# A change to a kernel

A Trainium2 kernel in raw Bass. Each change is traced through the code before it is run; then its result is given, and at the end why.

## The inputs

The reference program's inputs, by name, type and shape:

~~~text
x: float32 [4, 32, 32, 768]
L0_conv_Wqkv: float32 [768, 2304]
L0_conv_Wproj: float32 [768, 768]
L0_conv_bproj: float32 [768]
L0_conv_rel_pos_h: float32 [63, 64]
L0_conv_rel_pos_w: float32 [63, 64]
L1_conv_qkv_w: float32 [768, 2304]
L1_conv_qkv_b: float32 [2304]
L1_conv_proj_w: float32 [768, 768]
L1_conv_proj_b: float32 [768]
L1_conv_rel_pos_h: float32 [95, 64]
L1_conv_rel_pos_w: float32 [95, 64]
~~~

## The kernel

This version passes the check below. Parts that the changes do not touch are left out, as marked.

~~~python
from contextlib import ExitStack
import concourse.bass as bass
from concourse import mybir
F32 = mybir.dt.float32
F32R = mybir.dt.float32r
ALU = mybir.AluOpType
ACT = mybir.ActivationFunctionType
AX_X = mybir.AxisListType.X
P = 128
LAYERS, B, HW, C = 2, 4, 32, 768
S = HW * HW
HEADS, HD = 12, 64
PAIRS = HEADS // 2
CT = C // P
TT = S // P
GROUPS = 32
HALF = 512
WC = 256
QKV_CHUNKS, PROJ_CHUNKS = 3 * C // WC, C // WC
CHUNKS = QKV_CHUNKS + PROJ_CHUNKS
OFFS = 2 * HW - 1
SCALE = HD ** -0.5
EPS = 1e-5
STEPS = 8
# ... lines 25 to 31 stand in the diff
    with ExitStack() as ctx:
        def sb(name, shape, dt=F32):
            return ctx.enter_context(nc.sbuf_tensor(name, shape, dt))
        def sem(name):
            return ctx.enter_context(nc.semaphore(name))
        sums_dram = nc.dram_tensor("sums_scratch", (LAYERS * B, HEADS, S), F32, kind="Internal").ap()
        recips_dram = nc.dram_tensor("recips_scratch", (LAYERS * B, HEADS, S), F32, kind="Internal").ap()
        qa = [sb("q_even", [P, CT, S]), sb("q_odd", [P, CT, S])]
        xT = qa[0]
        attn = qa[0]
        k32 = sb("k32", [P, CT, S])
        recip = k32
        v32 = sb("v32", [P, TT, C])
        resid = v32
# ... lines 46 to 48 left out
        xin = qa[1][:, :, :].rearrange("p m s -> p (m s)").rearrange("p (t c) -> p t c", t=TT)
        sumrow = sb("sumrow", [P, S])
        codes = sb("codes", [P, S])
# ... lines 52 to 59 left out
        gstat = sb("gstat", [GROUPS, 4])
        cmean = sb("cmean", [P, CT])
        crstd = sb("crstd", [P, CT])
        dev = sb("dev", [P, CT])
# ... lines 64 to 70 stand in the diff
                  sumrow[:, :].rearrange("p (a n) -> p a n", n=P)]
        def windows(e, kind, first, count):
            base = tab[own[e], kind, first:first + 1]
            return bass.AP(tensor=base.tensor, offset=base.offset, ap=[list(base.ap[0]), [1, count], [1, HW]])
        R = sb("R", [P, 18 * S], F32R)
        def rtile(i):
            return R[:, i * S:(i + 1) * S]
        Qh, Kh, Ql, Q3, K3 = ([rtile(7 * e + i) for e in range(2)] for i in range(5))
        V1, V0 = ([rtile(7 * e + i).rearrange("p (t m) -> p t m", t=TT) for e in range(2)] for i in (5, 6))
        Ph = [rtile(14), rtile(15)]
        Pl = [rtile(16), rtile(17)]
        xh = [rtile(3 + 2 * k) for k in range(CT)]
        xl = [rtile(4 + 2 * k) for k in range(CT)]
        def wsplit(slot, low):
            o = (0 if slot else 15 * S) + low * CT * WC
            return R[:, o:o + CT * WC].rearrange("p (k n) -> p k n", k=CT)
        own = [slice(0, HD), slice(HD, P)]
        other = [slice(HD, P), slice(0, HD)]
        first_other = [HD, 0]
        ps = ctx.enter_context(nc.psum_tensor("ps", [P, 8, HALF], F32))
        def D(i):
            return ps[:, 2 * i:2 * i + 2, :].rearrange("p a n -> p (a n)")
# ... lines 93 to 95 left out
        x_loaded = sem("x_loaded")
        resid_loaded = sem("resid_loaded")
        copied = sem("copied")
        w_loaded = [sem("w_loaded0"), sem("w_loaded1")]
        primed = sem("primed")
        gate = sem("gate")
# ... lines 102 to 110 left out
        xn_ready = sem("xn_ready")
        xh_ready = sem("xh_ready")
        xs_ready = sem("xs_ready")
        wh_ready = sem("wh_ready")
        ws_ready = sem("ws_ready")
# ... lines 116 to 118 left out
        rel_done = sem("rel_done")
        rel_act = sem("rel_act")
# ... lines 121 to 127 stand in the diff
        low_ready = sem("low_ready")
        v1_ready = sem("v1_ready")
        v0_ready = sem("v0_ready")
        max_done = sem("max_done")
        max_taken = sem("max_taken")
        row_done = sem("row_done")
        row_ready = sem("row_ready")
        sc_done = sem("sc_done")
        probs_ready = sem("probs_ready")
        lo_ready = sem("lo_ready")
        pv_done = sem("pv_done")
        out_taken = sem("out_taken")
        sum_taken = sem("sum_taken")
        sum_stored = [sem("sum_stored0"), sem("sum_stored1")]
        rs_loaded = sem("rs_loaded")
        rs_ready = sem("rs_ready")
        rs_stored = sem("rs_stored")
# ... lines 145 to 151 stand in the diff
        stored = sem("stored")
        block = ctx.enter_context(nc.Block())
        def rel_out(op, ps, dst, r, base, on_act):
# ... lines 155 to 165 left out
        def _(sp):
# ... lines 167 to 178 left out
            with sp.Fori(0, LAYERS * B) as lb:
# ... lines 180 to 190 left out
                with sp.Fori(0, PAIRS - 1) as p:
                    for e in range(2):
                        sp.wait_ge(sum_taken, 2 * (2 * (PAIRS * lb + p) + e) + 4)
                        sp.sem_inc(gate, 1)
# ... lines 195 to 227 stand in the diff
            sp.sem_inc(gate, 1)
        @block.tensor
        def _(pe):
            def three(out, a, b, first, last):
# ... lines 232 to 264 stand in the diff
                pe.matmul(ps[0:TT, 4, 0:P], nmax[:, e, :], idt[:, :], start=True, stop=True).then_inc(row_done, 1)
            def scores(e, n, u, s, i, guarded=True):
                if i == 0 and u == 0:
                    pe.wait_ge(low_ready, 2 * (n + 1))
# ... lines 269 to 298 left out
            def pair(g, last_pair):
                for t in range(2 * STEPS):
# ... lines 301 to 304 left out
                    for what in ORDER[u]:
# ... lines 306 to 313 left out
                        elif what == "R":
                            max_row(1 - e, n + 1)
                        else:
# ... lines 317 to 325 stand in the diff
                    last = pe.transpose(D(2 + c % 2)[:, t * P:(t + 1) * P], xin[:, t, c * P:(c + 1) * P], idt[:, :])
                last.then_inc(tr_done, 1)
            def group_sums(n, value):
                if value == 0:
# ... lines 330 to 337 left out
            def group_spread(n, value):
                if value == 0:
                    pe.wait_ge(norm_dve, 7 * n + 1)
                else:
                    pe.wait_ge(norm_pool, n + 1)
                for c in range(CT):
                    last = pe.matmul(ps[:, 5 + 2 * value, c:c + 1], membt[:, c, :], gstat[:, 2 * value:2 * value + 1], start=True, stop=True)
# ... lines 345 to 362 stand in the diff
                    qk_tile(m)
                pe.wait_ge(mt_act, CT * (lb + 1))
# ... lines 365 to 367 left out
                for r in range(HW):
# ... lines 369 to 371 left out
                    for i in range(2):
# ... lines 373 to 378 left out
                        M = table.shape[-1]
                        last = pe.matmul(ps[0:M, r % 8, i * CT * HW:(i + 1) * CT * HW].rearrange("p (m w) -> p m w", m=CT),
                                         table, moving, start=True, stop=True)
                    last.then_inc(rel_done, 1)
                pe.wait_ge(rel_act, HW * (lb + 1))
                pe.wait_ge(rel_dve, HW * (lb + 1))
                for m in range(CT, 2 * CT):
# ... lines 386 to 438 stand in the diff
                return act.activation(out, in_, ACT.Copy)
            def w_high(n, j):
                act.wait_ge(w_loaded[j % 2], 16 * (CHUNKS // 2 * n + j // 2 + 1))
                copy(wsplit(j % 2, 0), wraw[:, j % 2, :, :]).then_inc(wh_ready, 1)
            def x_out(n, c):
                act.wait_ge(tr_done, CT * n + c + 1)
                copy(xT[:, c, :], D(2 + c % 2)).then_inc(xt_ready, 1)
# ... lines 446 to 449 left out
            def split_v(e, pr):
                copy(V1[e][:, :, own[e]], v32[:, :, bass.ds(pr * P + e * HD, HD)]).then_inc(v1_ready, 1)
            def exps(u, s):
                act.wait_ge(sc_done, s + 1)
                act.wait_ge(lo_ready, s + 1)
                act.activation(p32[:, u % 2, :], D(u % 2), ACT.Exp).then_inc(probs_ready, 1)
                act.wait_ge(pv_done, s + 1)
                act.activation(Ph[u % 2], D(u % 2), ACT.Exp).then_inc(probs_ready, 1)
            def out_half(e, pr, s, half):
# ... lines 459 to 467 stand in the diff
                    e, u = t // STEPS, t % STEPS
# ... lines 469 to 475 stand in the diff
                        split_v(1 - e, p + e)
                    if u == ROW_AT and not last_pair:
                        act.wait_ge(sc_done, STEPS * (n + 1))
                        key_high(e, p + 1)
# ... lines 480 to 502 stand in the diff
                for e, at_row, at_col in ((0, 64, 96), (1, 0, 32)):
                    for dst, at, first in ((by_row, at_row, 0), (by_col[0], at_col, 0), (by_col[1], at_col, 24)):
                        kind, count = int(dst is not by_row), dst.shape[1]
                        copy(dst[own[e], :, at:at + HW], windows(e, kind, first, count)).then_inc(tab_ready, 1)
# ... lines 507 to 513 left out
                for r in range(HW):
                    act.wait_ge(rel_done, HW * lb + r + 1)
                    rel_out(act.activation, ps, qa[1], r, 0, True).then_inc(rel_act, 1)
# ... lines 517 to 558 stand in the diff
                dve.tensor_tensor(Pl[u % 2], p32[:, u % 2, :], Ph[u % 2], ALU.subtract).then_inc(lo_ready, 1)
            def query_high(e, pr):
                dve.tensor_copy(Qh[e], qa[e][:, bass.ds(pr, 1), :].rearrange("p a s -> p (a s)")).then_inc(qh_ready, 1)
            def row(e, n):
                dve.wait_ge(row_done, n + 1)
                r = first_other[e]
                dve.tensor_tensor(Q3[e][r:r + TT, :].rearrange("p (t q) -> p t q", t=TT),
                                  ps[0:TT, 4:5, 0:P].to_broadcast([TT, TT, P]),
                                  codes[0:TT, :].rearrange("p (t q) -> p t q", t=TT), ALU.mult).then_inc(row_ready, 1)
            def sum_half(e, g, s, half):
                dve.wait_ge(pv_done, s + 3)
                if half == 0:
# ... lines 571 to 595 stand in the diff
                        dve.wait_ge(sc_done, STEPS * (n + 1))
                        query_high(e, p + 1)
                    ahead = 2 if u > ROW_AT else 1
# ... lines 599 to 621 stand in the diff
                    dve.bn_stats(stats[:, c, 6 * half:6 * half + 6], xT[:, c, half * HALF:(half + 1) * HALF]).then_inc(stat_ready, 1)
            def x_aggregate(n):
                dve.wait_ge(stat_ready, 2 * CT * (n + 1))
                dve.sem_inc(gate, 1)
                for c in range(CT):
                    dve.bn_aggr(mv[:, c, :], stats[:, c, :]).then_inc(aggr_ready, 1)
# ... lines 628 to 642 left out
            def normalise(n):
                dve.wait_ge(norm_pe, 4 * n + 4)
                dve.tensor_copy(crstd[:, :], ps[:, 7, 0:CT]).then_inc(norm_dve, 1)
                dve.wait_ge(norm_dve, 7 * (n + 1))
# ... lines 647 to 654 stand in the diff
            for c in range(CT):
                x_stats(0, c)
            x_aggregate(0)
            means_in(0)
# ... lines 659 to 668 stand in the diff
                    if m == 0:
                        dve.wait_ge(xs_ready, CT * (lb + 1))
# ... lines 671 to 676 left out
                for m in range(CT):
                    dve.wait_ge(mt_done, 2 * CT * lb + CT + m + 1)
                    dve.tensor_scalar(k32[:, m, :], D((CT + m) % 4), qkb[:, CT + m:CT + m + 1], SCALE,
# ... lines 680 to 743 stand in the diff
            pool.memset(gstat[:, 3:4], -0.5).then_inc(primed, 1)
            pool.wait_ge(primed, 1)
            def w_low(lb, j):
                pool.wait_ge(wh_ready, CHUNKS * lb + j + 1)
                pool.tensor_tensor(wsplit(j % 2, 1), wraw[:, j % 2, :, :], wsplit(j % 2, 0), ALU.subtract).then_inc(ws_ready, 1)
            def split_qk(e, pr, n, v_tiles=None):
                pool.wait_ge(qh_ready, n + 1)
                pool.tensor_tensor(Ql[e], qa[e][:, bass.ds(pr, 1), :].rearrange("p a s -> p (a s)"), Qh[e],
# ... lines 752 to 758 stand in the diff
                pool.wait_ge(low_ready, 2 * (n + 1))
                pool.sem_inc(gate, 1)
            def split_v(e, pr, n):
                pool.wait_ge(v1_ready, n + 1)
                pool.tensor_tensor(V0[e][:, :, own[e]], v32[:, :, bass.ds(pr * P + e * HD, HD)], V1[e][:, :, own[e]],
                                   ALU.subtract).then_inc(v0_ready, 1)
            def inverse_deviation(n):
                pool.wait_ge(norm_dve, 7 * n + 6)
# ... lines 767 to 797 stand in the diff
           L1_conv_qkv_w, L1_conv_qkv_b, L1_conv_proj_w, L1_conv_proj_b, L1_conv_rel_pos_h, L1_conv_rel_pos_w):
# ... lines 799 to 830 left out
    out = nc.dram_tensor("state", ((LAYERS + 1) * B, S, C), F32, kind="ExternalOutput").ap()
# ... lines 832 to 834 left out
~~~

## The check

Each version is built for the chip and then run in the instruction-level simulator with its race detector on. The run must end, and the outputs must be finite and agree with the reference within bounds. A version can fail by a data race, a semaphore race, a deadlock, NaN or inf, wrong values, a read of memory that it has not written, or a refusal by the build. The simulator fills memory that was never written with NaN and refuses most reads of bytes that still belong to an earlier tile. The race detector takes semaphore waits and drains, with what follows from them, as order. Queue order serves between TensorE's matmuls and transposes, except in the row-tile case below; on another engine it does not order a compute instruction's write after an earlier compute instruction's read, whatever the distance. It also counts as data races, when nothing orders them, two engines on one PSUM bank and 32-partition quadrant, reads included; two matmuls from different row tiles of one tiling mode into one bank and quadrant; and two Pool instructions in which different Q7 cores both read or both write the same 16 partitions, the cores being counted from each operand's start partition. A wait on an engine's compute instruction covers its earlier compute instructions. Most reads of SBUF or PSUM bytes last written under another tensor's name are refused, padding included.

## Change 1, to the kernel above

~~~diff
--- before.py
+++ after.py
@@ -25,7 +25,8 @@
 AHEAD = 2
 ORDER = ["SSV2V", "SSV3V", "SS4VV", "S5SVV", "6SSVV7", "SSVRV", "VVSS0", "SSVV1"]
 TAKES = [[2], [3], [4], [5, 6], [7], [], [0], [1]]
-EARLY = HEADS - 2
+RECIPS = 2 * 16 * (PAIRS - 1) + 16
+V_PLACE = (0, 1, 2, 3, 0, 3)
 ROW_AT = 5
 def two_layers(nc, x, wqkv, wproj, qk_bias, v_bias, proj_bias, rel, code, ident, member, member_t,
                state):
@@ -64,7 +65,7 @@
         dev2 = sb("dev2", [P, CT])
         cvar = sb("cvar", [P, CT])
         nmax = sb("nmax", [P, 2, TT])
-        rs = sb("rs", [P, EARLY * S // P])
+        rs = sb("rs", [P, 2 * S // P])
         k32_flat = k32[:, :, :].rearrange("p m s -> p (m s)")
         by_row = k32_flat[:, 0:HW * 96].rearrange("p (a n) -> p a n", n=96)
         by_col = [k32_flat[:, HW * 96:].rearrange("p (a n) -> p a n", n=P),
@@ -121,7 +122,9 @@
         rel_dve = sem("rel_dve")
         v_done = sem("v_done")
         v_evac = sem("v_evac")
+        code_ready = sem("code_ready")
         fill_dve = sem("fill_dve")
+        fill_done = sem("fill_done")
         qh_ready = sem("qh_ready")
         kh_ready = sem("kh_ready")
         q3_ready = sem("q3_ready")
@@ -145,7 +148,10 @@
         recip_loaded = sem("recip_loaded")
         an_ready = sem("an_ready")
         ah_ready = sem("ah_ready")
-        as_ready = sem("as_ready")
+        al_pool = sem("al_pool")
+        al_dve = sem("al_dve")
+        v_dead = sem("v_dead")
+        y_dead = sem("y_dead")
         xb_ready = sem("xb_ready")
         y_done = sem("y_done")
         y_evac = sem("y_evac")
@@ -195,33 +201,36 @@
                         r = first_other[e]
                         sp.dma_start(sums_dram[bass.ds(lb, 1), bass.ds(2 * p + e, 1), :].rearrange("a h s -> (a h) s"),
                                      sumrow[r:r + 1, :]).then_inc(sum_stored[e], 16)
-                for e in range(2):
-                    sp.wait_ge(sum_stored[e], 16 * (PAIRS - 1) * (lb + 1) + 16)
+                    for e in range(2):
+                        sp.wait_ge(sum_stored[e], 16 * ((PAIRS - e) * lb + p) + 32)
+                        sp.sem_inc(gate, 1)
+                    sp.dma_start(rs[:, :], sums_dram[bass.ds(lb, 1), bass.ds(2 * p, 2)].rearrange("a h s -> (a h s)").rearrange("(p n) -> p n", p=P)).then_inc(rs_loaded, 16)
+                    sp.wait_ge(rs_ready, PAIRS * lb + p + 1)
                     sp.sem_inc(gate, 1)
-                sp.dma_start(rs[:, :], sums_dram[bass.ds(lb, 1), 0:EARLY].rearrange("a h s -> (a h s)").rearrange("(p n) -> p n", p=P)).then_inc(rs_loaded, 16)
-                sp.wait_ge(v0_ready, HEADS * (lb + 1))
+                    sp.dma_start(recips_dram[bass.ds(lb, 1), bass.ds(2 * p, 2)].rearrange("a h s -> (a h s)").rearrange("(p n) -> p n", p=P), rs[:, :]).then_inc(rs_stored, 16)
+                    sp.wait_ge(rs_stored, 16 * (PAIRS * lb + p + 1))
+                    sp.sem_inc(gate, 1)
+                    for e in range(2):
+                        src = recips_dram[bass.ds(lb, 1), bass.ds(2 * p + e, 1), :].rearrange("a h s -> (a h) s").to_broadcast([HD, S])
+                        sp.dma_start(recip[own[e], bass.ds(p, 1), :].rearrange("p a s -> p (a s)"), src).then_inc(recip_loaded, 16)
+                h = HEADS - 2
+                sp.wait_ge(sum_taken, 2 * (HEADS * lb + h) + 4)
                 sp.sem_inc(gate, 1)
-                sp.wait_ge(copied, 16)
+                sp.dma_start(sums_dram[bass.ds(lb, 1), h], sumrow[HD:HD + 1, :]).then_inc(sum_stored[0], 16)
+                sp.wait_ge(sum_stored[0], 16 * PAIRS * (lb + 1) + 16)
                 sp.sem_inc(gate, 1)
-                sp.dma_start(resid[:, :, :], state[bass.ds(lb, 1)].rearrange("a (t p) c -> p (a t) c", p=P)).then_inc(resid_loaded, 16)
-                sp.wait_ge(rs_ready, lb + 1)
+                sp.dma_start(rs[:, 0:S // P], sums_dram[bass.ds(lb, 1), h].rearrange("a s -> (a s)").rearrange("(p n) -> p n", p=P)).then_inc(rs_loaded, 16)
+                sp.wait_ge(rs_ready, PAIRS * (lb + 1))
                 sp.sem_inc(gate, 1)
-                sp.dma_start(recips_dram[bass.ds(lb, 1), 0:EARLY].rearrange("a h s -> (a h s)").rearrange("(p n) -> p n", p=P), rs[:, :]).then_inc(rs_stored, 16)
-                sp.wait_ge(rs_stored, 16 * (lb + 1))
+                sp.dma_start(recips_dram[bass.ds(lb, 1), h].rearrange("a s -> (a s)").rearrange("(p n) -> p n", p=P), rs[:, 0:S // P]).then_inc(rs_stored, 16)
+                sp.wait_ge(rs_stored, 16 * PAIRS * (lb + 1))
                 sp.sem_inc(gate, 1)
-                sp.wait_ge(low_ready, 2 * HEADS * (lb + 1))
-                sp.sem_inc(gate, 1)
-                for e in range(2):
-                    src = recips_dram[bass.ds(lb, 1), 0:EARLY].rearrange("a (p e) s -> a e p s", e=2)[:, e].to_broadcast([HD, PAIRS - 1, S])
-                    sp.dma_start(recip[own[e], 0:PAIRS - 1, :], src).then_inc(recip_loaded, 16)
-                sp.wait_ge(q3_ready, HEADS * (lb + 1))
-                sp.sem_inc(gate, 1)
-                sp.dma_start(xin, state[bass.ds(lb + 1, 1)].rearrange("a (t p) c -> p (a t) c", p=P)).then_inc(x_loaded, 16)
+                sp.dma_start(sumrow[own[0], :], recips_dram[bass.ds(lb, 1), h].to_broadcast([HD, S])).then_inc(recip_loaded, 16)
                 load_chunk(lb, layer, QKV_CHUNKS + 2)
                 following = (lb + 1) % (LAYERS * B) // B
                 load_chunk(lb + 1, following, 0)
                 load_chunk(lb + 1, following, 1)
-                sp.wait_ge(y_evac, CT * (lb + 1) + 1)
+                sp.wait_ge(y_evac, CT * (lb + 1) + 2)
                 sp.sem_inc(gate, 1)
                 sp.dma_start(state[bass.ds(lb + B, 1)].rearrange("a (t p) c -> p (a t) c", p=P), resid[:, :, :]).then_inc(stored, 16)
             sp.wait_ge(stored, 16 * LAYERS * B + 16)
@@ -232,33 +241,37 @@
                 pe.matmul(out, a[0], b[0], start=first, stop=False)
                 pe.matmul(out, a[0], b[1], start=False, stop=False)
                 return pe.matmul(out, a[1], b[0], start=False, stop=last)
-            def transposed_weights_tile(slot, m, dst, first_image_tile=None):
+            def transposed_weights_tile(slot, m, dst, image):
                 cols = slice(m * P, (m + 1) * P)
                 for half in range(2):
                     toks = slice(half * HALF, (half + 1) * HALF)
                     for k in range(CT):
-                        if first_image_tile is not None and half == 0:
-                            pe.wait_ge(xs_ready, CT * first_image_tile + k + 1)
+                        if image is not None and half == 0:
+                            pe.wait_ge(xs_ready, CT * image + k + 1)
                         last = three(dst[:, toks], (wsplit(slot, 0)[:, k, cols], wsplit(slot, 1)[:, k, cols]),
                                      (xh[k][:, toks], xl[k][:, toks]), k == 0, k == CT - 1)
                 return last
-            def token_tile(slot, t, dst):
-                toks = slice(t * P, (t + 1) * P)
-                for k in range(CT):
-                    last = three(dst, (xh[k][:, toks], xl[k][:, toks]),
-                                 (wsplit(slot, 0)[:, k, :], wsplit(slot, 1)[:, k, :]), k == 0, k == CT - 1)
+            def token_group(slot, half, k, dst):
+                for i in range(4):
+                    toks = slice((4 * half + i) * P, (4 * half + i + 1) * P)
+                    last = three(dst[:, i * WC:(i + 1) * WC], (xh[k][:, toks], xl[k][:, toks]),
+                                 (wsplit(slot, 0)[:, k, :], wsplit(slot, 1)[:, k, :]),
+                                 k == 0 and i % 2 == 0, k == CT - 1 and i % 2 == 1)
                 return last
-            def max_tile(e, n, j, guarded=True):
+            def max_tile(e, n, j, first=False):
                 if j == 0:
                     pe.wait_ge(qh_ready, n + 1)
                     pe.wait_ge(kh_ready, n + 1)
-                    if guarded:
+                    if not first:
                         pe.wait_ge(row_ready, n)
-                else:
+                elif not first:
                     pe.wait_ge(max_taken, STEPS * n + j)
+                elif j >= 2:
+                    pe.wait_ge(max_taken, STEPS * n + j - 1)
+                dst = D(1) if first and j % 2 else D(2)
                 for half in range(2):
                     ks = slice(half * HALF, (half + 1) * HALF)
-                    last = pe.matmul(D(2)[:, ks], Qh[e][:, j * P:(j + 1) * P], Kh[e][:, ks], start=True, stop=True)
+                    last = pe.matmul(dst[:, ks], Qh[e][:, j * P:(j + 1) * P], Kh[e][:, ks], start=True, stop=True)
                 last.then_inc(max_done, 1)
             def max_row(e, n):
                 pe.wait_ge(max_taken, STEPS * (n + 1))
@@ -317,9 +330,12 @@
                             max_tile((e + ahead) % 2, n + ahead, int(what))
                         if what in parts:
                             parts[what] += 1
-            def transposes(n, c):
+            def transposes(n, c, after_attention=True):
                 if c == 0:
                     pe.wait_ge(x_loaded, 16 * (n + 1))
+                if c == 1 and after_attention:
+                    pe.wait_ge(out_taken, 2 * HEADS * n + 2)
+                    pe.wait_ge(sum_taken, 2 * HEADS * n + 2)
                 if c >= 2:
                     pe.wait_ge(xt_ready, CT * n + c - 1)
                 for t in range(TT):
@@ -345,18 +361,19 @@
                 last.then_inc(norm_pe, 1)
             pe.wait_ge(consts, 64)
             for c in range(CT):
-                transposes(0, c)
+                transposes(0, c, after_attention=False)
             for value in range(2):
                 group_sums(0, value)
                 group_spread(0, value)
             with pe.Fori(0, LAYERS * B) as lb:
-                pe.wait_ge(y_evac, CT * lb + 1)
                 def qk_tile(m):
                     if m % 2 == 0:
                         pe.wait_ge(ws_ready, CHUNKS * lb + m // 2 + 3)
                     last = transposed_weights_tile(m // 2 % 2, m % 2, D(m % 4), lb if m == 0 else None)
                     last.then_inc(mt_done, 1)
                 for m in range(CT):
+                    if m < 2:
+                        pe.wait_ge(y_evac, CT * lb + m + 1)
                     if m >= 4:
                         pe.wait_ge(mt_act, CT * lb + m - 3)
                         pe.wait_ge(mt_dve, 3 * CT * lb + 2 * (m - 3))
@@ -386,53 +403,65 @@
                     if m >= CT + 4:
                         pe.wait_ge(mt_dve, 3 * CT * lb + 2 * CT + m - CT - 3)
                     qk_tile(m)
+                n0 = HEADS * lb
                 pe.wait_ge(mt_dve, 3 * CT * (lb + 1))
-                for j in range(2 * CT // 2, QKV_CHUNKS):
+                for j in range(CT, QKV_CHUNKS):
                     pe.wait_ge(ws_ready, CHUNKS * lb + j + 3)
-                    for t in range(TT):
-                        d = 2 * (j - CT) + t // 4
-                        if d >= 4 and t % 4 == 0:
-                            pe.wait_ge(v_evac, CT * lb + d - 3)
-                        last = token_tile(j % 2, t, D(d % 4)[:, t % 4 * WC:(t % 4 + 1) * WC])
-                        if t % 4 == 3:
+                    for half in range(2):
+                        d = 2 * (j - CT) + half
+                        if d >= 4:
+                            pe.wait_ge(v_evac, CT * lb + (1 if d == 4 else 4))
+                        for k in range(CT):
+                            last = token_group(j % 2, half, k, D(V_PLACE[d]))
+                            if d == 5:
+                                last.then_inc(v_dead, 1)
+                            if d == 4 and k < 4:
+                                if k == 0:
+                                    pe.wait_ge(v_evac, CT * lb + 3)
+                                max_tile(0, n0, 2 * k, first=True)
+                                max_tile(0, n0, 2 * k + 1, first=True)
+                            if d == 5 and k == 1:
+                                max_row(0, n0)
+                        if d < 5:
                             last.then_inc(v_done, 1)
-                        if j == QKV_CHUNKS - 1:
-                            if t == 0:
-                                pe.wait_ge(v_evac, CT * lb + 3)
-                            max_tile(0, HEADS * lb, t, guarded=False)
-                n0 = HEADS * lb
-                max_row(0, n0)
-                pe.wait_ge(v_evac, CT * (lb + 1))
-                pe.wait_ge(fill_dve, 8 * lb + 2)
+                pe.wait_ge(fill_dve, 4 * lb + 2)
                 for u in range(AHEAD):
                     for i in range(2):
                         scores(0, n0, u, None, i, guarded=False)
                 for j in range(2):
                     max_tile(1, n0 + 1, j)
+                pe.wait_ge(v_evac, CT * (lb + 1))
+                pe.sem_inc(gate, 1)
                 with pe.Fori(0, PAIRS - 1) as p:
                     pair(PAIRS * lb + p, False)
                 pair(PAIRS * lb + PAIRS - 1, True)
-                pe.wait_ge(as_ready, CT * (lb + 1))
                 pe.wait_ge(probs_ready, 4 * STEPS * PAIRS * (lb + 1))
-                pe.wait_ge(out_taken, 2 * HEADS * (lb + 1) + 2)
-                pe.wait_ge(sum_taken, 2 * HEADS * (lb + 1) + 2)
                 n = lb + 1
-                between = {(0, 1): lambda: transposes(n, 0), (0, 3): lambda: transposes(n, 1),
-                           (0, 5): lambda: transposes(n, 2), (0, 7): lambda: transposes(n, 3),
-                           (1, 1): lambda: transposes(n, 4), (1, 3): lambda: transposes(n, 5),
-                           (1, 5): lambda: group_sums(n, 0), (1, 7): lambda: group_spread(n, 0),
-                           (2, 1): lambda: group_sums(n, 1), (2, 4): lambda: group_spread(n, 1)}
-                for j in range(PROJ_CHUNKS):
-                    pe.wait_ge(ws_ready, CHUNKS * lb + QKV_CHUNKS + j + 3)
-                    for t in range(TT):
-                        d = 2 * j + t // 4
-                        if d >= 2 and t % 4 == 0:
-                            pe.wait_ge(y_evac, CT * lb + d)
-                        last = token_tile((QKV_CHUNKS + j) % 2, t, D(d % 2)[:, t % 4 * WC:(t % 4 + 1) * WC])
-                        if t % 4 == 3:
+                between = {(0, 1): lambda: transposes(n, 0), (0, 5): lambda: transposes(n, 1),
+                           (1, 1): lambda: transposes(n, 2), (1, 3): lambda: transposes(n, 3),
+                           (1, 5): lambda: transposes(n, 4), (2, 1): lambda: transposes(n, 5),
+                           (2, 4): lambda: group_sums(n, 0), (3, 0): lambda: group_spread(n, 0),
+                           (3, 2): lambda: group_sums(n, 1), (3, 5): lambda: group_spread(n, 1)}
+                for d in range(CT):
+                    j, half = QKV_CHUNKS + d // 2, d % 2
+                    if half == 0:
+                        pe.wait_ge(ws_ready, CHUNKS * lb + j + 3)
+                    if d >= 2:
+                        pe.wait_ge(y_evac, CT * lb + d + 1)
+                    for k in range(CT):
+                        if d == 0 and k == 0:
+                            pe.wait_ge(al_pool, 2 * (lb + 1))
+                        if d == 0 and k >= 2:
+                            pe.wait_ge(al_dve, 5 * lb + k - 1)
+                        if d == 1 and k == CT - 1:
+                            pe.wait_ge(al_dve, 5 * (lb + 1))
+                        last = token_group(j % 2, half, k, D(half))
+                        if d == CT - 1:
+                            last.then_inc(y_dead, 1)
+                        elif k == CT - 1:
                             last.then_inc(y_done, 1)
-                        if (j, t) in between:
-                            between[j, t]()
+                        if (d, k) in between:
+                            between[d, k]()
         @block.scalar
         def _(act):
             def copy(out, in_):
@@ -459,9 +488,11 @@
                 act.wait_ge(pv_done, s + 3)
                 copy(attn[own[e], bass.ds(pr, 1), half * HALF:(half + 1) * HALF].rearrange("p a s -> p (a s)"),
                      ps[own[e], 6 + half, :]).then_inc(out_taken, 1)
-            def attn_high(lb, c):
-                act.wait_ge(an_ready, CT * lb + c + 1)
-                copy(xh[c], attn[:, c, :]).then_inc(ah_ready, 1)
+            def attn_high(c, toks=slice(None)):
+                copy(xh[c][:, toks], attn[:, c, toks]).then_inc(ah_ready, 1)
+            def x_high(n, k):
+                act.wait_ge(xn_ready, CT * n + k + 1)
+                copy(xh[k], xT[:, k, :]).then_inc(xh_ready, 1)
             def pair(lb, p, last_pair):
                 g = PAIRS * lb + p
                 for t in range(2 * STEPS):
@@ -469,7 +500,7 @@
                     n, s = 2 * g + e, 2 * STEPS * g + t
                     if not (last_pair and t + AHEAD >= 2 * STEPS):
                         exps((t + AHEAD) % STEPS, s + AHEAD)
-                    if u % 4 == 3 and not last_pair:
+                    if u % 4 == 3 and not (last_pair and e == 1):
                         out_half(e, p, s, u // 4)
                     if u == 1 and not (last_pair and e == 1):
                         act.wait_ge(pv_done, STEPS * n + 2)
@@ -480,23 +511,33 @@
                     if u == 2 and not (last_pair and e == 1):
                         act.wait_ge(sc_done, STEPS * n)
                         query_copy(1 - e, p + e)
-                    if last_pair and t == 8:
-                        act.wait_ge(sc_done, STEPS * n)
+                    if last_pair and t == 3:
+                        act.wait_ge(q3_ready, HEADS * (lb + 1))
+                        act.wait_ge(low_ready, 2 * HEADS * (lb + 1))
+                        act.wait_ge(copied, 16)
+                        act.dma_start(xin, state[bass.ds(lb + 1, 1)].rearrange("a (t p) c -> p (a t) c", p=P)).then_inc(x_loaded, 16)
+                        act.wait_ge(v0_ready, HEADS * (lb + 1))
+                        act.dma_start(resid[:, :, :], state[bass.ds(lb, 1)].rearrange("a (t p) c -> p (a t) c", p=P)).then_inc(resid_loaded, 16)
+                    if last_pair and t == 7:
+                        act.wait_ge(sc_done, STEPS * (n + 1))
+                        act.wait_ge(an_ready, PAIRS * lb + 4)
+                        attn_high(0)
                         w_high(lb, QKV_CHUNKS)
-                    if last_pair and t in (12, 13):
+                    if last_pair and t == 9:
                         act.wait_ge(pv_done, STEPS * n + 2)
-                        attn_high(lb, t - 12)
+                        attn_high(1)
                     if last_pair and t in (14, 15):
                         act.wait_ge(sc_done, STEPS * (n + 1))
-                        attn_high(lb, t - 12)
+                        if t == 15:
+                            act.wait_ge(an_ready, PAIRS * lb + 5)
+                        attn_high(t - 12)
             for c in range(CT):
                 x_out(0, c)
             w_high(0, 0)
+            for k in range(CT):
+                x_high(0, k)
             with act.Fori(0, LAYERS * B) as lb:
-                act.wait_ge(y_done, CT * lb + 1)
-                for c in range(CT):
-                    act.wait_ge(xn_ready, CT * lb + c + 1)
-                    copy(xh[c], xT[:, c, :]).then_inc(xh_ready, 1)
+                act.wait_ge(y_dead, CT * lb + 1)
                 w_high(lb, 1)
                 act.wait_ge(small, 32 * (lb + 1))
                 act.wait_ge(tab_zero, 2 * (lb + 1))
@@ -517,42 +558,51 @@
                 for m in range(CT + 1, 2 * CT, 2):
                     act.wait_ge(mt_done, 2 * CT * lb + m + 1)
                     w_high(lb, m // 2 + 2)
-                act.wait_ge(v_done, CT * lb + 2)
+                act.wait_ge(v_done, 5 * lb + 2)
                 w_high(lb, QKV_CHUNKS - 1)
-                act.wait_ge(v_done, CT * lb + 4)
+                act.wait_ge(v_done, 5 * lb + 4)
                 copy(Kh[0][other[0], :], codes[HD:P, :])
                 key_high(0, 0)
-                act.wait_ge(v_done, CT * (lb + 1))
+                act.wait_ge(v_dead, CT * lb + 1)
                 query_copy(0, 0)
-                act.wait_ge(v_evac, CT * (lb + 1))
+                act.wait_ge(v_dead, CT * lb + 2)
                 split_v(0, 0)
-                copy(Kh[1][other[1], :], codes[HD:P, :])
+                act.wait_ge(code_ready, lb + 1)
                 key_high(1, 0)
                 exps(0, 2 * STEPS * PAIRS * lb)
                 exps(1, 2 * STEPS * PAIRS * lb + 1)
                 with act.Fori(0, PAIRS - 1) as p:
                     pair(lb, p, False)
                 pair(lb, PAIRS - 1, True)
+                attn_high(4)
                 act.wait_ge(pv_done, 2 * STEPS * PAIRS * (lb + 1) + 2)
-                attn_high(lb, 4)
+                act.wait_ge(an_ready, PAIRS * (lb + 1))
+                act.wait_ge(out_taken, 2 * HEADS * (lb + 1) + 1)
+                attn_high(5, slice(0, HALF))
                 w_high(lb, QKV_CHUNKS + 1)
-                attn_high(lb, 5)
-                for c in range(4):
+                act.wait_ge(out_taken, 2 * HEADS * (lb + 1) + 2)
+                attn_high(5, slice(HALF, S))
+                act.wait_ge(al_pool, 2 * (lb + 1))
+                x_out(lb + 1, 0)
+                act.wait_ge(al_dve, 5 * (lb + 1))
+                for c in range(1, 5):
                     x_out(lb + 1, c)
-                act.wait_ge(y_done, CT * lb + 3)
+                act.wait_ge(y_done, 5 * lb + 2)
                 w_high(lb, QKV_CHUNKS + 2)
-                for c in range(4, CT):
-                    x_out(lb + 1, c)
-                act.wait_ge(y_done, CT * lb + 5)
+                x_out(lb + 1, 5)
+                act.wait_ge(y_done, 5 * lb + 4)
                 w_high(lb + 1, 0)
+                for k in range(CT):
+                    act.wait_ge(y_dead, CT * lb + k + 2)
+                    x_high(lb + 1, k)
         @block.vector
         def _(dve):
             for ring, free in ((ws_ready, 2), (lo_ready, 2), (pv_done, 2), (out_taken, 2), (sum_taken, 2),
-                               (y_done, 1), (y_evac, 1), (stored, 16), (sum_stored[0], 16), (sum_stored[1], 16)):
+                               (y_dead, 1), (y_evac, 2), (stored, 16), (sum_stored[0], 16), (sum_stored[1], 16)):
                 dve.sem_inc(ring, free)
-            def max_take(e, n, j):
+            def max_take(e, n, j, first=False):
                 dve.wait_ge(max_done, STEPS * n + j + 1)
-                dve.tensor_reduce(nmax[:, e, j:j + 1], D(2), AX_X, ALU.max, negate=True).then_inc(max_taken, 1)
+                dve.tensor_reduce(nmax[:, e, j:j + 1], D(1) if first and j % 2 else D(2), AX_X, ALU.max, negate=True).then_inc(max_taken, 1)
             def low(u, s):
                 dve.wait_ge(probs_ready, 2 * (s + 1))
                 dve.wait_ge(pv_done, s + 1)
@@ -571,25 +621,31 @@
                     dve.wait_ge(sum_stored[e], 16 * g + 16)
                 r = first_other[e]
                 dve.tensor_copy(sumrow[r:r + 1, half * HALF:(half + 1) * HALF], ps[r:r + 1, 6 + half, :]).then_inc(sum_taken, 1)
-            def norm_half(e, lb, s, half):
+            def invert_row(lb, a, b, last=False):
+                e = 1
+                half = a // HALF
+                inverse = dve.reciprocal(sumrow[own[e], a:b], ps[other[e], 6 + half, a - half * HALF:b - half * HALF])
+                if last:
+                    inverse.then_inc(sum_taken, 1)
+            def norm_half(lb, half):
+                e = 1
                 cols = slice(half * HALF, (half + 1) * HALF)
-                dve.wait_ge(pv_done, s + 3)
-                for row_of in range(2):
-                    dve.wait_ge(sum_stored[row_of], 16 * (PAIRS - 1) * (lb + 1) + 16)
-                dve.reciprocal(sumrow[own[e], cols], ps[other[e], 6 + half, :]).then_inc(sum_taken, 1)
-                dve.wait_ge(sum_taken, 2 * HEADS * lb + 2 * (HEADS - 2 + e) + half + 3)
+                dve.wait_ge(sum_taken, 2 * HEADS * (lb + 1) + half + 1)
                 dve.tensor_tensor(attn[own[e], PAIRS - 1, cols], ps[own[e], 6 + half, :], sumrow[own[e], cols],
                                   ALU.mult).then_inc(out_taken, 1)
-            def attn_norm(lb, c):
-                dve.tensor_tensor(attn[:, c, :], attn[:, c, :], recip[:, c, :], ALU.mult).then_inc(an_ready, 1)
-            def attn_low(lb, c):
-                dve.wait_ge(ah_ready, CT * lb + c + 1)
-                dve.tensor_tensor(xl[c], attn[:, c, :], xh[c], ALU.subtract).then_inc(as_ready, 1)
-            def pair(lb, p, last_pair):
+            def attn_low(lb, c, count, toks=slice(None)):
+                dve.wait_ge(ah_ready, 7 * lb + count)
+                dve.tensor_tensor(xl[c][:, toks], attn[:, c, toks], xh[c][:, toks], ALU.subtract).then_inc(al_dve, 1)
+            def recips(lb, count, cols):
+                dve.wait_ge(rs_loaded, 16 * (PAIRS * lb + count))
+                dve.reciprocal(rs[:, cols], rs[:, cols]).then_inc(rs_ready, 1)
+            def pair(lb, p, last_pair, first_pair=False):
                 g = PAIRS * lb + p
                 for t in range(2 * STEPS):
                     e, u = t // STEPS, t % STEPS
                     n, s = 2 * g + e, 2 * STEPS * g + t
+                    if u == ROW_AT and e == 0 and first_pair:
+                        dve.wait_ge(fill_done, 4 * lb + 1)
                     if u == ROW_AT and not (last_pair and e == 1):
                         row(1 - e, n + 1)
                     if u == ROW_AT and not last_pair:
@@ -599,23 +655,27 @@
                     if not (last_pair and e + ahead > 1):
                         for j in TAKES[u]:
                             max_take((e + ahead) % 2, n + ahead, j)
-                    if u == 6 and not last_pair:
-                        sum_half(e, (PAIRS - 1) * lb + p, s - 3, 0)
+                    if last_pair and t in (12, 13):
+                        if t == 12:
+                            dve.wait_ge(pv_done, s + 2)
+                            dve.wait_ge(sum_stored[0], 16 * PAIRS * (lb + 1) + 16)
+                        for i in range(2):
+                            a = (2 * (t - 12) + i) * HALF // 4
+                            invert_row(lb, a, a + HALF // 4, last=a + HALF // 4 == HALF)
+                    if u == 6 and not (last_pair and e == 1):
+                        sum_half(e, (PAIRS - e) * lb + p, s - 3, 0)
                     if not (last_pair and t + AHEAD >= 2 * STEPS):
                         low((t + AHEAD) % STEPS, s + AHEAD)
-                    if u == 7 and not last_pair:
-                        sum_half(e, (PAIRS - 1) * lb + p, s, 1)
-                    if last_pair and t == 5:
-                        dve.wait_ge(rs_loaded, 16 * (lb + 1))
-                        dve.reciprocal(rs[:, :], rs[:, :]).then_inc(rs_ready, 1)
-                    if last_pair and t >= 11:
-                        if t == 11:
-                            dve.wait_ge(recip_loaded, 32 * (lb + 1))
-                        attn_norm(lb, t - 11)
-                    if last_pair and t in (14, 15):
-                        attn_low(lb, t - 14)
-                    if last_pair and u % 4 == 3:
-                        norm_half(e, lb, s, u // 4)
+                    if u == 7 and not (last_pair and e == 1):
+                        sum_half(e, (PAIRS - e) * lb + p, s, 1)
+                    if t == 4 and not first_pair:
+                        recips(lb, p, slice(None))
+                    if last_pair and t == 11:
+                        recips(lb, PAIRS, slice(0, S // P))
+                    if last_pair and t == 14:
+                        norm_half(lb, 0)
+                    if last_pair and t == 15:
+                        attn_low(lb, 2, 3)
             def x_stats(n, c):
                 dve.wait_ge(xt_ready, CT * n + c + 1)
                 for half in range(2):
@@ -647,8 +707,14 @@
                 for c in range(CT):
                     dve.tensor_scalar(xT[:, c, :], xT[:, c, :], cmean[:, c:c + 1], crstd[:, c:c + 1],
                                       ALU.subtract, ALU.mult).then_inc(xn_ready, 1)
+            def x_low(n, k):
+                dve.wait_ge(xh_ready, CT * n + k + 1)
+                dve.tensor_tensor(xl[k], xT[:, k, :], xh[k], ALU.subtract).then_inc(xs_ready, 1)
             def y_out(lb, d):
-                dve.wait_ge(y_done, CT * lb + d + 2)
+                if d < CT - 1:
+                    dve.wait_ge(y_done, (CT - 1) * lb + d + 1)
+                else:
+                    dve.wait_ge(y_dead, CT * (lb + 1) + 1)
                 t0, cols = d % 2 * 4, slice(d // 2 * WC, (d // 2 + 1) * WC)
                 out = resid[:, t0:t0 + 4, cols]
                 dve.tensor_tensor(out, D(d % 2).rearrange("p (t n) -> p t n", t=4), out, ALU.add).then_inc(y_evac, 1)
@@ -659,10 +725,9 @@
             deviations(0)
             variances_in(0)
             normalise(0)
+            for k in range(CT):
+                x_low(0, k)
             with dve.Fori(0, LAYERS * B) as lb:
-                for c in range(CT):
-                    dve.wait_ge(xh_ready, CT * lb + c + 1)
-                    dve.tensor_tensor(xl[c], xT[:, c, :], xh[c], ALU.subtract).then_inc(xs_ready, 1)
                 dve.wait_ge(small, 32 * (lb + 1))
                 for m in range(CT):
                     dve.wait_ge(mt_act, CT * lb + m + 1)
@@ -680,64 +745,72 @@
                                       ALU.add, ALU.mult).then_inc(mt_dve, 1)
                 dve.wait_ge(rowb_loaded, 32 * lb + 16)
                 def v_out(d):
-                    dve.wait_ge(v_done, CT * lb + d + 1)
+                    if d < CT - 1:
+                        dve.wait_ge(v_done, (CT - 1) * lb + d + 1)
+                    else:
+                        dve.wait_ge(v_dead, CT * (lb + 1))
                     t0, cols = d % 2 * 4, slice(d // 2 * WC, (d // 2 + 1) * WC)
                     bias = rowb[:, cols].rearrange("p (a n) -> p a n", a=1).to_broadcast([P, 4, WC])
-                    dve.tensor_tensor(v32[:, t0:t0 + 4, cols], D(d % 4).rearrange("p (t n) -> p t n", t=4), bias,
+                    dve.tensor_tensor(v32[:, t0:t0 + 4, cols], D(V_PLACE[d]).rearrange("p (t n) -> p t n", t=4), bias,
                                       ALU.add).then_inc(v_evac, 1)
-                for d in range(4):
+                for d in range(3):
                     v_out(d)
+                dve.wait_ge(v_done, 5 * lb + 4)
                 query_high(0, 0)
-                for half in range(2):
-                    for j in range(4):
-                        max_take(0, HEADS * lb, 4 * half + j)
-                    if half == 0:
-                        v_out(4)
-                dve.wait_ge(v_done, CT * (lb + 1))
+                v_out(3)
+                n0 = HEADS * lb
+                for j in range(TT):
+                    max_take(0, n0, j, first=True)
+                v_out(4)
                 def fill(tile, value):
                     dve.memset(tile.bitcast(F32), value).then_inc(fill_dve, 1)
+                dve.wait_ge(v_dead, CT * lb + 1)
                 fill(Q3[0][other[0], :], 0.0)
+                dve.wait_ge(fill_dve, 4 * lb + 1)
+                row(0, n0)
                 fill(K3[0][other[0], :], 1.0)
-                dve.wait_ge(fill_dve, 8 * lb + 1)
-                row(0, HEADS * lb)
-                v_out(5)
-                query_high(1, 0)
+                dve.wait_ge(v_dead, CT * lb + 2)
                 fill(V1[0][:, :, other[0]], 1.0)
                 fill(V0[0][:, :, other[0]], 0.0)
-                fill(Q3[1][other[1], :], 0.0)
-                fill(K3[1][other[1], :], 1.0)
-                fill(V1[1][:, :, other[1]], 1.0)
-                fill(V0[1][:, :, other[1]], 0.0)
-                for u in range(AHEAD):
-                    low(u, 2 * STEPS * PAIRS * lb + u)
-                for j in range(2):
-                    max_take(1, HEADS * lb + 1, j)
-                with dve.Fori(0, PAIRS - 1) as p:
-                    pair(lb, p, False)
+                dve.wait_ge(v_dead, CT * lb + 3)
+                dve.tensor_copy(Kh[1][other[1], :], codes[HD:P, :]).then_inc(code_ready, 1)
+                query_high(1, 0)
+                v_out(5)
+                max_take(1, n0 + 1, 0)
+                low(0, 2 * STEPS * PAIRS * lb)
+                max_take(1, n0 + 1, 1)
+                low(1, 2 * STEPS * PAIRS * lb + 1)
+                pair(lb, 0, False, first_pair=True)
+                with dve.Fori(0, PAIRS - 2) as i:
+                    pair(lb, i + 1, False)
                 pair(lb, PAIRS - 1, True)
-                for c in range(2, CT):
-                    if c == CT - 1:
-                        dve.wait_ge(out_taken, 2 * HEADS * (lb + 1) + 2)
-                        dve.sem_inc(an_ready, 1)
-                    attn_low(lb, c)
+                attn_low(lb, 3, 4)
+                attn_low(lb, 4, 5)
+                attn_low(lb, 5, 6, slice(0, HALF))
+                dve.wait_ge(pv_done, 2 * STEPS * PAIRS * (lb + 1) + 2)
+                invert_row(lb, HALF, S, last=True)
+                norm_half(lb, 1)
                 n = lb + 1
+                attn_low(lb, 5, 7, slice(HALF, S))
+                x_stats(n, 0)
+                dve.wait_ge(xb_ready, TT // 2 * (2 * lb + 1))
+                y_out(lb, 0)
+                for c in range(1, 4):
+                    x_stats(n, c)
                 dve.wait_ge(xb_ready, TT * (lb + 1))
-                x_stats(n, 0)
-                y_out(lb, 0)
-                x_stats(n, 1)
-                x_stats(n, 2)
                 y_out(lb, 1)
-                x_stats(n, 3)
-                x_stats(n, 4)
+                for c in range(4, CT):
+                    x_stats(n, c)
+                x_aggregate(n)
                 y_out(lb, 2)
-                x_stats(n, 5)
-                x_aggregate(n)
                 means_in(n)
-                y_out(lb, 3)
                 deviations(n)
                 variances_in(n)
+                y_out(lb, 3)
+                normalise(n)
                 y_out(lb, 4)
-                normalise(n)
+                for k in range(CT):
+                    x_low(n, k)
                 y_out(lb, 5)
         @block.gpsimd
         def _(pool):
@@ -752,7 +825,7 @@
                                    ALU.subtract).then_inc(low_ready, 1)
                 pool.wait_ge(kh_ready, n + 1)
                 if v_tiles is not None:
-                    pool.wait_ge(v_done, v_tiles)
+                    pool.wait_ge(v_dead, v_tiles)
                 pool.wait_ge(low_ready, 2 * n + 1)
                 pool.tensor_tensor(K3[e][own[e], :], k32[own[e], bass.ds(pr, 1), :].rearrange("p a s -> p (a s)"),
                                    Kh[e][own[e], :], ALU.subtract).then_inc(low_ready, 1)
@@ -767,31 +840,60 @@
                 pool.tensor_tensor(gstat[:, 2:3], gstat[:, 1:2], gstat[:, 3:4], ALU.pow).then_inc(norm_pool, 1)
                 pool.wait_ge(norm_pool, n + 1)
                 pool.sem_inc(gate, 1)
+            def fill(tile, value):
+                pool.memset(tile.bitcast(F32), value).then_inc(fill_done, 1)
+            def normalise(lb, p):
+                pool.wait_ge(recip_loaded, RECIPS * lb + 32 * (p + 1))
+                pool.wait_ge(out_taken, 2 * HEADS * lb + 4 * (p + 1) + 2)
+                tile = attn[:, bass.ds(p, 1), :].rearrange("p a s -> p (a s)")
+                pool.tensor_tensor(tile, tile, recip[:, bass.ds(p, 1), :].rearrange("p a s -> p (a s)"), ALU.mult).then_inc(an_ready, 1)
+            def attn_low(lb, c):
+                pool.wait_ge(ah_ready, 7 * lb + c + 1)
+                pool.tensor_tensor(xl[c], attn[:, c, :], xh[c], ALU.subtract).then_inc(al_pool, 1)
+            def splits(lb, p, previous):
+                for e in range(2):
+                    n = HEADS * lb + 2 * p + e
+                    split_v(1 - e, p + e, n + 1)
+                    split_qk(e, p + 1, n + 2)
+                    if previous is not None and e == 0:
+                        normalise(lb, previous)
             w_low(0, 0)
             inverse_deviation(0)
             with pool.Fori(0, LAYERS * B) as lb:
-                pool.wait_ge(y_done, CT * lb + 1)
+                pool.wait_ge(y_dead, CT * lb + 1)
                 pool.sem_inc(gate, 1)
                 pool.memset(k32_flat, 0.0).then_inc(tab_zero, 1)
                 pool.memset(sumrow[:, :], 0.0).then_inc(tab_zero, 1)
                 for j in range(1, QKV_CHUNKS):
                     w_low(lb, j)
                 n0 = HEADS * lb
-                split_qk(0, 0, n0, CT * (lb + 1))
+                split_qk(0, 0, n0, CT * lb + 1)
                 split_v(0, 0, n0)
+                pool.wait_ge(v_dead, CT * (lb + 1))
+                pool.sem_inc(gate, 1)
+                fill(Q3[1][other[1], :], 0.0)
+                fill(K3[1][other[1], :], 1.0)
                 split_qk(1, 0, n0 + 1)
-                with pool.Fori(0, PAIRS - 1) as p:
-                    for e in range(2):
-                        n = n0 + 2 * p + e
-                        split_v(1 - e, p + e, n + 1)
-                        split_qk(e, p + 1, n + 2)
+                fill(V1[1][:, :, other[1]], 1.0)
+                fill(V0[1][:, :, other[1]], 0.0)
+                splits(lb, 0, None)
+                with pool.Fori(0, PAIRS - 2) as i:
+                    splits(lb, i + 1, i)
                 split_v(1, PAIRS - 1, n0 + HEADS - 1)
+                normalise(lb, PAIRS - 2)
+                for c in range(2):
+                    attn_low(lb, c)
+                w_low(lb, QKV_CHUNKS)
+                pool.wait_ge(recip_loaded, RECIPS * (lb + 1))
+                pool.wait_ge(out_taken, 2 * HEADS * (lb + 1))
+                tile = attn[own[0], PAIRS - 1, :]
+                pool.tensor_tensor(tile, tile, sumrow[own[0], :], ALU.mult).then_inc(an_ready, 1)
                 pool.wait_ge(resid_loaded, 16 * (lb + 1))
                 pool.wait_ge(rowb_loaded, 32 * (lb + 1))
                 for t in range(TT):
                     pool.tensor_tensor(resid[:, t, :], resid[:, t, :], rowb[:, :], ALU.add).then_inc(xb_ready, 1)
-                for j in range(QKV_CHUNKS, CHUNKS):
-                    w_low(lb, j)
+                w_low(lb, QKV_CHUNKS + 1)
+                w_low(lb, QKV_CHUNKS + 2)
                 inverse_deviation(lb + 1)
                 w_low(lb + 1, 0)
 def kernel(x, L0_conv_Wqkv, L0_conv_Wproj, L0_conv_bproj, L0_conv_rel_pos_h, L0_conv_rel_pos_w,
~~~

### Trace

1. Hunks in order.
   - Constants: `RECIPS` = 2·16·5+16 = 176, `V_PLACE`; `rs` becomes [P,16].
   - Semaphores: `code_ready`, `fill_done`, `al_pool`, `al_dve`, `v_dead`, `y_dead` added, `as_ready` removed.
   - SP: sums and reciprocals go out per pair, and head 10 alone lands in `sumrow[own[0]]`; the `xin` and `resid` loads move to ACT.
   - PE: `token_group` runs k outermost; max tiles alternate D(1) and D(2); V and projection loops have new waits.
   - ACT: `attn_high`, `x_high` and new release waits.
   - DVE: `invert_row`, `norm_half`, `recips`, `x_low`, reordered fills and y_out.
   - Pool: fills, `normalise`, `attn_low`, last half-tile product.

2. `token_group` flags. A D is two banks, each holding two 256-column pieces. `k == 0 and i % 2 == 0` gives start on the first matmul of each bank only; piece i=1 then finds its bits clear and overwrites, and every later k adds. The Trainium skill's PSUM page describes this idiom (first_mm only on the first matmul of the bank, disjoint columns). Values are right.

3. V tiles. d=4 writes D(0) after `v_evac` ≥ 6lb+1, d=5 writes D(3) after ≥ 6lb+4, and the max tiles in D(1), D(2) follow ≥ 6lb+3. Max tile j=2 waits `max_taken` ≥ 8n+1, j=3 waits 8n+2, so each slot has been read. DVE takes j from D(1) when odd, D(2) when even, matching PE. `max_row` in bank 4 waits all 8. No bank is shared.

4. R tiles. `xh[k]`,`xl[k]` are rtiles 3+2k, 4+2k; `v_dead` counts k+1 in d=5. Q3[0],K3[0] (3,4) follow count 1; V1[0],V0[0] (5,6) count 2; Qh[1],Kh[1] (7,8) count 3; Pool's Q3[1]..V0[1] fills count 6. Qh[0],Kh[0] (0,1) lie in slot 1, free at `v_done` 5lb+4. DVE's four fills precede `v_out(5)`, which PE waits for before the pairs. `row(1)` in the first pair waits `fill_done` 4lb+1; K3[1] fill precedes `low_ready`, V fills precede `v0_ready`. All covered.

5. Could the start of the image deadlock? PE's d=4 needs `query_high(0,0)` and `key_high(0,0)`, both released by `v_done` 5lb+4, issued at d=3. DVE takes eight maxima, then `v_out(4)`; PE needs no more before d=5. `max_tile(1,...)` needs `row(0)`, DVE issues it after `max_row`. It runs through.

6. Last pair. ACT t=7 waits all e=0 scores before xh0 (Q3[0]); t=9 waits `pv_done` 8n+2, which with the initial 2 means every earlier head's pv, before xh1 (V1[0]); t=14 waits all scores before xh2, xh3. xh5 (V0[1]) waits all pv. `invert_row` at t=12 waits s+2, steps to t=11, so bank 6 is complete while PE writes bank 7. `al_dve` gets 5 counts, `al_pool` 2; PE's k=2 wants 1, k=5 wants 4, d=1 k=5 wants 5. They agree.

7. Projection. `y_evac` starts at 2 and gains 6: d=2 wants 6lb+3, `y_out(0)`; d=5 wants 6lb+6, `y_out(3)`. Next image m=0 wants `y_out(4)`, m=1 `y_out(5)`. `y_dead` starts at 1, and `x_high(k)` wants 6lb+k+2. Transposes 0..5 precede the y_done that the DVE stats come before; group sums and spreads also fit. No cycle appears.

8. Sums. `sum_stored[0]` gains 6 stores an image, `[1]` 5; waits `16 * ((PAIRS - e) * lb + p) + 32` agree with the initial 16. `recips(lb, p)` in pair p serves pair p-1; t=11 serves count 6. `rs` is reloaded only after `rs_stored`. Sizes: 2048 = 128·16, 1024 = 128·8.

9. `recip_loaded` is shared by all reciprocal DMAs: two of 16 per pair p, then one more into `sumrow`. Pool waits `RECIPS * lb + 32 * (p + 1)`. Question: can the next DMA's increments meet the wait for pair p? SP never waits on `recip_loaded`.
   Middle trip, p=0: pair 1's DMAs follow `rs_ready` for count 2, which DVE raises in pair 2 at t=4. By then low(5), low(6) have needed pv of head 4, hence Pool's `split_v(0, 2)`, queued behind `normalise(lb, 0)` and its wait. Ordered.
   p=3: pair 4's DMAs follow DVE's t=4 in pair 5, which needed pv of head 10 and so `split_v(0,5)`, queued behind `normalise(lb, 3)`. Ordered.

10. Last trip, p=4, lb=0. The two DMAs into `recip[..., 4]` bring the count from 128 to 160, issued after DVE t=4. The next is `sp.dma_start(sumrow[own[0], :], ...).then_inc(recip_loaded, 16)`. SP's waits ahead of it: `sum_taken` 24 (DVE t=7), `sum_stored[0]`, `rs_ready` 6 (DVE t=11), `rs_stored`. Pool's order is `split_v(1, 5)`, then `normalise(lb, 4)` waiting `recip_loaded` ≥ 160. Does anything before DVE t=11 need what follows that wait?
    pv of head 11 needs only `split_v(1, 5)`, which is ahead. ACT t=3 wants `v0_ready` 12, also ahead. ACT t=7 wants `an_ready` 4, given by `normalise(3)`; the want of 5 comes at t=15. `al_pool` and `ws_ready` for chunk 9 are needed only after the pairs. Nothing holds the sumrow DMA back.

11. So the doubt is whether, with 144 reached by one of pair 4's DMAs, the sumrow DMA's 16 can make 160 while the other has not landed, and Pool reads `recip[:, 4]`. The DMA page of the Trainium skill says completion is not FIFO per issuing engine, and that two DMAs in flight on one semaphore can pass a wait early. One SP queue alone would not close it. In ordinary timing the earlier ones land first, so values would probably be right.

12. Other shared counters. `out_taken`: Pool's 24(lb+1) mixes ACT and DVE increments, but `norm_half(0)` follows pv of head 11, which reuses banks 6 and 7 after ACT's head-10 copies (the pv wait is in left-out lines). `x_loaded`, `resid_loaded` have one DMA per image. The `stored` waits for the `xin` load on ACT stand in left-out lines.

13. Weighing: buffers, banks and counts close, and no deadlock is found. The sumrow DMA shares `recip_loaded` with pair 4's loads, and SP never waits on `recip_loaded` ahead of it, on any image. The forecast is a semaphore race report; a data race on `recip[:, 4]` would be the same doubt seen otherwise.

Verdict before the run: it fails with a semaphore race (chance of passing: 23 in 100).

### Result

The version failed with a data race.

~~~text
RaceCondition: Single-core race (core 0)
WRITE(R) without proper synchronization with prior op READ(R) which is PE instruction #2347, but this WRITE is only synchronized with PE instructions through #2344.
Prior Instruction I-2444 :  PE Matmult out=[dt.float32@ps_set+3584:[[4096, 128], [1, 512]]] in=[dt.float32r@R_set+14336:[[18432, 128], [1, 512]], dt.float32r@R_set+12800:[[18432, 128], [1, 128]]] start_tensor_calc=False stop_tensor_calc=False tile_size=(128, 128) tile_position=(0, 0) 
Current Instruction I-4776 : DVE TensorTensor wait:S[ah_ready]>=R[DVE_tmp_4773] out=[dt.float32r@R_set+12288:[[18432, 128], [1, 1024]]] in=[dt.float32@q_even_set+4096:[[6144, 128], [1, 1024]], dt.float32r@R_set+11264:[[18432, 128], [1, 1024]]] op=AluOpType.subtract  update:S[al_dve]++1
~~~

## Trying a fix

The message orders DVE after PE only through #2344, while #2347 still reads `R`. Offset 12800 = 12*1024+512 is `V1[1]`, token tile 4; 14336 is `Ph[0]`; ps 3584 is bank 7: head 11's PV, step 6. The write at 12288 is `xl[4]`, the same tile, from `attn_low(lb, 4, 5)`. The change's ACT code issues `attn_high(4)` before its final `pv_done` wait, because `xh[4]` is `K3[1]`; so `ah_ready` proves only scores finished. DVE must wait for all PV; its existing final wait can move ahead. `xl[2]` and `xl[3]` need only scores; `xl[5]` already follows ACT's PV wait. Separately, as a precaution on step 11's `recip_loaded` doubt, SP is also made to see 160 before the `sumrow` load adds 16.

~~~diff
--- before.py
+++ after.py
@@ -225,4 +225,6 @@
                 sp.dma_start(recips_dram[bass.ds(lb, 1), h].rearrange("a s -> (a s)").rearrange("(p n) -> p n", p=P), rs[:, 0:S // P]).then_inc(rs_stored, 16)
                 sp.wait_ge(rs_stored, 16 * PAIRS * (lb + 1))
+                sp.sem_inc(gate, 1)
+                sp.wait_ge(recip_loaded, RECIPS * (lb + 1) - 16)
                 sp.sem_inc(gate, 1)
                 sp.dma_start(sumrow[own[0], :], recips_dram[bass.ds(lb, 1), h].to_broadcast([HD, S])).then_inc(recip_loaded, 16)
@@ -786,7 +788,7 @@
                 pair(lb, PAIRS - 1, True)
                 attn_low(lb, 3, 4)
+                dve.wait_ge(pv_done, 2 * STEPS * PAIRS * (lb + 1) + 2)
                 attn_low(lb, 4, 5)
                 attn_low(lb, 5, 6, slice(0, HALF))
-                dve.wait_ge(pv_done, 2 * STEPS * PAIRS * (lb + 1) + 2)
                 invert_row(lb, HALF, S, last=True)
                 norm_half(lb, 1)
~~~

The moved wait covers every PV read of `V1[1]` before `xl[4]` is written. It adds no cycle: the last PV needs no later DVE work, and the next `attn_low` already depends on ACT's same wait. On SP, 176*(lb+1)-16 counts only DMAs already issued, so the last increment follows those counted for Pool. No space is added. The main risk is another ordering fault in left-out lines or a later image. Chance of passing: 72 in 100.

The patched version passed the check.

The run confirms that the two hunks together pass; the `sp.wait_ge` hunk was not tested alone and the patched version was not run on a chip. The moved wait cures the race: `xl[4]` is no longer written while head 11's last two PV steps may still read `V1[1]`. "proves only scores finished" is false: ACT's `exps` had also waited for PV through t=13. "step 6" rests on left-out PV lines.

## Why change 1 failed

The deciding rule, that a write must be ordered after earlier reads on another engine by waits or drains and what follows from them, comes from the check. The earlier kernel had ACT's last `pv_done` wait before `attn_high(lb, 4)`, so its `ah_ready` increment carried that order to DVE. The Trainium skill's page "Trainium Architecture — The Big Picture" calls unsynchronised concurrent access to the same memory a real hazard, so a chip could also corrupt head 11.

The trace in hindsight. Step 6 is where it went wrong: it listed xh0, xh1, xh2, xh3 and xh5, left out xh4 and every xl tile, and then said of the `al_dve` and `al_pool` counts that "They agree". It matched counts but never asked what `xl[4]` overwrites, and step 13 then claimed "buffers, banks and counts close". Step 4 had already printed xl[k] as tile 4+2k. The printed ACT code has `attn_high(4)` directly above the `pv_done` wait, so the gap was visible.

The `recip_loaded` race suspected in steps 9 to 11 was not what the message reported, and no run shows that the check would report it. The `sumrow` load's increment was not ordered after Pool's wait, but steps 9 to 11 did not weigh what SP's `rs_stored` wait, for a later store on the same queue, proves of the increments which Pool's wait counts. The patched version makes SP wait for the counted increments before the load.

To carry over. When a copy that releases a later write is moved ahead of a wait, list every buffer written behind its semaphore, map each to the tiles it aliases, and check that the remaining waits cover the last reader of each, not only of the copy's own destination.
